# A change to a kernel

A Trainium2 kernel in raw Bass. Each change is traced through the code before it is run; then its result is given, and at the end why.

## The inputs

The reference program's inputs, by name, type and shape:

~~~text
x: float32 [6250, 128]
src: int32 [106250]
dst: int32 [106250]
edge_weight: float32 [106250]
L0_gnn_weight: float32 [256, 128]
L1_gnn_W1: float32 [257, 128]
L1_gnn_b1: float32 [128]
L1_gnn_W2: float32 [128, 128]
L1_gnn_b2: float32 [128]
L1_gnn_U1: float32 [256, 128]
L1_gnn_c1: float32 [128]
L1_gnn_U2: float32 [128, 128]
L1_gnn_c2: float32 [128]
L2_gnn_mlp_w1: float32 [256, 64]
L2_gnn_mlp_b1: float32 [64]
L2_gnn_mlp_w2: float32 [64, 1]
L2_gnn_mlp_b2: float32 [1]
L2_gnn_conv_w: float32 [128, 128]
L2_gnn_conv_b: float32 [128]
L3_gnn_Wq: float32 [128, 128]
L3_gnn_bq: float32 [128]
L3_gnn_Wk: float32 [128, 128]
L3_gnn_bk: float32 [128]
L3_gnn_Wv: float32 [128, 128]
L3_gnn_bv: float32 [128]
L3_gnn_Wskip: float32 [128, 128]
L3_gnn_bskip: float32 [128]
L3_gnn_Wbeta: float32 [384, 1]
~~~

## The kernel

This version passes the check below. Parts that the changes do not touch are left out, as marked.

~~~python
from contextlib import ExitStack
import concourse.bass as bass
from concourse import mybir
F32 = mybir.dt.float32
I32 = mybir.dt.int32
BF16 = mybir.dt.bfloat16
U8 = mybir.dt.uint8
ALU = mybir.AluOpType
ACT = mybir.ActivationFunctionType
AX = mybir.AxisListType.X
P = 128
N, E, D = 6250, 106250, 128
HID = 64
HEADS, HEAD = 4, 32
BT = 4
BE = BT * P
SLOTS = 4
DEEP = 8
PACED = 32
TILES = -(-E // (P * BT * SLOTS)) * BT * SLOTS
BATCHES = TILES // BT
EP = TILES * P
NT = -(-N // P)
# ... lines 24 to 32 stand in the diff
W3 = D + HEADS
W2 = HID + D
LO = 7
HIGH = NP // P
def need(eng, sem, n):
    eng.wait_ge(sem, n + 1)
def room(eng, sem, n, depth):
    if isinstance(n, int) and n < depth:
        return
    eng.wait_ge(sem, n - depth + 1)
def landed(eng, sems, k, r, dmas=1):
    eng.wait_ge(sems[k], 16 * dmas * (r + 1))
def stored(eng, sems, k, r, dmas=1):
    if isinstance(r, int) and r < 1:
        return
    eng.wait_ge(sems[k], 16 * dmas * r)
def pipeline(eng, count, slots, stages, first=0):
    lag_max = max(lag for lag, _ in stages)
    head = -(-(lag_max + slots) // slots)
    base, rounds = first // slots, count // slots
    def step(r0, k0, peeled):
        for lag, f in stages:
            q = k0 - lag
            k, r = q % slots, r0 + q // slots
            n = r * slots + k
            if peeled and not first <= n < count:
                continue
            f(n, k, r)
    for s in range(first, min(base + head, rounds) * slots):
        step(s // slots, s % slots, True)
    if rounds > base + head:
        with eng.Fori(base + head, rounds) as i:
            for k0 in range(slots):
                step(i, k0, False)
    for s in range(max(rounds, 0) * slots, count + lag_max):
        step(s // slots, s % slots, True)
class Phase:
    def __init__(self, nc, name):
        self.nc, self.name, self.sems, self.ctx = nc, name, [], ExitStack()
    def __enter__(self):
        return self
    def sb(self, name, shape, dtype=F32):
        return self.ctx.enter_context(self.nc.sbuf_tensor(f"{self.name}_{name}", shape, dtype))
    def ps(self, name, shape=(P, BE), dtype=F32):
        return self.ctx.enter_context(self.nc.psum_tensor(f"{self.name}_{name}", list(shape), dtype))
    def sem(self, name):
        s = self.nc.alloc_semaphore(name=f"{self.name}_{name}")
        self.sems.append(s)
        return s
    def slot_sems(self, name, count):
        return [self.sem(f"{name}{k}") for k in range(count)]
# ... lines 84 to 89 left out
class Chain:
    def __init__(self, eng, sem, per=0):
        self.eng, self.sem, self.per, self.j, self.n = eng, sem, per, 0, 0
# ... lines 93 to 99 left out
def rows(tile):
# ... lines 101 to 103 left out
def build(nc, d, out):
    with ExitStack() as ctx:
        def sb(name, shape, dtype=F32):
            return ctx.enter_context(nc.sbuf_tensor(name, shape, dtype))
        def dram(name, shape, dtype=F32):
# ... lines 109 to 112 left out
        g["src"] = sb("src", [P, TILES + SLOTS * BT], I32)
        g["x"] = sb("x", [P, NT, D])
        g["xT"] = sb("xT", [P, NT * P])
        g["side_src"] = sb("side_src", [len(SIDE_BATCHES), P], I32)
        g["last"] = sb("last", [P, NT], I32)
        g["first"] = sb("first", [P, NT], I32)
# ... lines 119 to 122 left out
        weights = {}
# ... lines 124 to 154 left out
        with ExitStack() as both:
            for name, shape, dtype in (("ew", [P, TILES], F32), ("kept_low", [P, BATCHES // SLOTS, BE], BF16), ("lane", [P, 1], F32),
                                       ("row", [P, HIGH], BF16), ("high", [P, TILES], F32)):
                g[name] = both.enter_context(nc.sbuf_tensor("c_" + name, shape, dtype))
# ... lines 159 to 163 left out
class Setup:
    def __init__(self, ph, d, g):
        self.d, self.g = d, g
        self.dst = [ph.sb(f"dst{j}", [P, TILES], I32) for j in range(3)]
        self.far = [ph.sb(f"far{j}", [P, TILES], BF16) for j in range(2)]
        self.src, self.low, self.same8 = ph.sb("src", [P, TILES], I32), ph.sb("low", [P, TILES], BF16), ph.sb("same8", [P, TILES], U8)
        self.heads, self.tails = ph.sb("heads", [1, TILES], I32), ph.sb("tails", [1, TILES + 1], I32)
        self.opens = ph.sb("opens", [1, 2, TILES], BF16)
# ... lines 172 to 178 stand in the diff
        self.loads = [
            (w["W0x"][:, :], d["L0_gnn_weight"][0:D, :]), (w["W0a"][:, :], d["L0_gnn_weight"][D:2 * D, :]),
            (max_in[:, 0:D], d["L1_gnn_W1"][0:D, :]), (max_in[:, D:2 * D], d["L1_gnn_W1"][D:2 * D, :]),
            (wide["W1w"][:, :], d["L1_gnn_W1"][2 * D:2 * D + 1, :].to_broadcast([P, D])),
            (w["W2"][:, :], d["L1_gnn_W2"]),
            (w["U1x"][:, :], d["L1_gnn_U1"][0:D, :]), (w["U1a"][:, :], d["L1_gnn_U1"][D:2 * D, :]),
            (w["U2"][:, :], d["L1_gnn_U2"]),
            (gate_in[:, 0:HID], d["L2_gnn_mlp_w1"][0:D, :]), (gate_in[:, W2:W2 + HID], d["L2_gnn_mlp_w1"][D:2 * D, :]),
            (w["M2"][:, :], d["L2_gnn_mlp_w2"]), (gate_in[:, HID:W2], d["L2_gnn_conv_w"]),
            (att_in[:, 0:D], d["L3_gnn_Wk"]), (att_in[:, D:2 * D], d["L3_gnn_Wv"]),
            (att_in[:, 2 * D:3 * D], d["L3_gnn_Wq"]), (w["Wskip"][:, :], d["L3_gnn_Wskip"]),
            (g["c1"][:, :], d["L1_gnn_c1"].rearrange("(p a) -> p a", a=1)),
            (g["b1"][:, :], d["L1_gnn_b1"].rearrange("(p a) -> p a", a=1)),
            (g["m1"][:, :], d["L2_gnn_mlp_b1"].rearrange("(p a) -> p a", a=1)),
            (wide["kvq"][:, 0:D], line(d["L3_gnn_bk"]).to_broadcast([P, D])),
            (wide["kvq"][:, D:2 * D], line(d["L3_gnn_bv"]).to_broadcast([P, D])),
            (wide["kvq"][:, 2 * D:3 * D], line(d["L3_gnn_bq"]).to_broadcast([P, D])),
            (wide["c2"][:, :], line(d["L1_gnn_c2"]).to_broadcast([P, D])),
            (wide["b2"][:, :], line(d["L1_gnn_b2"]).to_broadcast([P, D])),
            (wide["conv_b"][:, :], line(d["L2_gnn_conv_b"]).to_broadcast([P, D])),
            (wide["bskip"][:, :], line(d["L3_gnn_bskip"]).to_broadcast([P, D])),
            (wide["m2"][:, :], line(d["L2_gnn_mlp_b2"]).to_broadcast([P, 1]))]
        self.loads += [(wide["beta"][:, j * D:(j + 1) * D],
                        d["L3_gnn_Wbeta"][j * D:(j + 1) * D, :].rearrange("n a -> a n").to_broadcast([P, D])) for j in range(3)]
# ... lines 203 to 210 stand in the diff
        sp.dma_start(self.heads[:, :], d["dst_lane"][0:1, :]).then_inc(self.s_rim, 16)
        sp.dma_start(self.tails[:, 1:TILES + 1], d["dst_lane"][P - 1:P, :]).then_inc(self.s_rim, 16)
        sp.dma_start(self.tails[:, 0:1], d["dst"][0:1].rearrange("(a n) -> a n", a=1)).then_inc(self.s_rim, 16)
    def sync_rows(self, sp):
        g, d, chunk = self.g, self.d, lambda a: a.rearrange("(p i) -> p i", p=P)
        sp.wait_ge(self.s_mask, 1)
        sp.dma_start(chunk(g["same"]), g["same_c"][:, :]).then_inc(self.s_same, 16)
        sp.wait_ge(self.s_mask, 2)
        sp.dma_start(chunk(g["fresh"]), self.far[0][:, :]).then_inc(self.s_w, 16)
        sp.wait_ge(self.s_mask, 3)
        sp.dma_start(chunk(g["ends"]), self.far[1][:, :]).then_inc(self.s_w, 16)
        sp.wait_ge(self.s_mask, 4)
        sp.dma_start(chunk(g["low"]), self.low[:, :]).then_inc(self.s_w, 16)
        sp.dma_start(chunk(g["same8"]), self.same8[:, :]).then_inc(self.s_w, 16)
        for j in range(2):
            sp.wait_ge(self.s_mask, 5 + j)
            sp.dma_start(chunk(g["dst2"][j, :]), self.halves[j][:, :]).then_inc(self.s_w, 16)
        sp.wait_ge(self.s_open, 1)
        sp.dma_start(g["open"].rearrange("(a j) t -> a j t", a=1), self.opens[:, :, :]).then_inc(self.s_w, 16)
        whole = TILES // P
        sp.dma_start(g["head_of"][:, 0:whole], d["dst_lane"][0:1, 0:whole * P].rearrange("a (c p) -> p (a c)", p=P), allow_slow_non_contiguous=True).then_inc(self.s_w, 16)
        sp.dma_start(g["head_of"][0:TILES - whole * P, whole:whole + 1], d["dst_lane"][0:1, whole * P:TILES].rearrange("a p -> p a"), allow_slow_non_contiguous=True).then_inc(self.s_w, 16)
# ... lines 233 to 238 left out
        for to, a in self.loads:
# ... lines 240 to 258 left out
        gp.affine_select(out=ident[:, :], in_=ident[:, :], compare_op=ALU.not_equal, fill=1.0, base=0,
                         pattern=[[-1, P]], channel_multiplier=1).then_inc(self.s_id, 1)
    def vector_first(self, v):
        g, dst, far, half_i, halves, opens = self.g, self.dst, self.far, self.half_i, self.halves, self.opens
# ... lines 263 to 265 left out
        v.tensor_tensor(g["same_c"][:, :], dst[1][:, :], dst[0][:, :], ALU.is_equal).then_inc(self.s_mask, 1)
        link(v.tensor_tensor(far[0][:, :], dst[1][:, :], dst[0][:, :], ALU.not_equal))
        v.tensor_scalar(far[0][:, :], far[0][:, :], FAR, None, ALU.mult).then_inc(self.s_mask, 1)
        link(v.tensor_tensor(far[1][:, :], dst[1][:, :], dst[2][:, :], ALU.not_equal))
        v.tensor_scalar(far[1][:, :], far[1][:, :], FAR, None, ALU.mult).then_inc(self.s_mask, 1)
        link(v.tensor_scalar(self.src[:, :], self.src[:, :], P - 1, None, ALU.bitwise_and))
        v.tensor_copy(self.same8[:, :], g["same_c"][:, :])
        v.tensor_copy(self.low[:, :], self.src[:, :]).then_inc(self.s_mask, 1)
# ... lines 274 to 282 left out
class NodeEdges:
# ... lines 284 to 286 left out
    def __init__(self, ph, d, g):
        self.d, self.g = d, g
        self.dst, self.work = (ph.sb(n, [P, TILES], I32) for n in ("dst", "dwork"))
        self.low, self.high = g["dlow"], g["dhigh"]
        self.row_i, self.row = ph.sb("row_i", [P, P], I32), ph.ps("row", (P, BE))
        self.hot_low = [ph.sb(f"hotl{k}", [P, self.HT, P], BF16) for k in range(self.HOTS)]
        self.hot_high = [ph.sb(f"hoth{k}", [P, self.HT, HIGH], BF16) for k in range(self.HOTS)]
        self.nought, self.unit = ph.sb("nought", [P, P], BF16), ph.sb("unit", [P, P], BF16)
        self.count = ph.sb("count", [P, HIGH])
        self.upto, self.before = ph.sb("upto", [HIGH, P]), ph.sb("before", [HIGH, 1])
        self.tri = ph.sb("tri", [HIGH, HIGH])
        self.a, self.b, self.c, self.e, self.f = (ph.sb(n, [P, NT]) for n in ("ta", "tb", "tc", "te", "tf"))
        self.first_i, self.part_i, self.last_i = (ph.sb(n, [P, NT], I32) for n in ("firsti", "parti", "lasti"))
        self.zero = ph.sb("zeros", [P, BT, D])
        self.p_count, self.p_turn = ph.ps("pH", (P, BE)), ph.ps("pG", (P, BE))
        self.s_fill = ph.slot_sems("fill", SLOTS)
        (self.s_dst, self.s_iota, self.s_tri, self.s_zero, self.s_made, self.s_hot, self.s_hist, self.s_off,
         self.s_tail, self.s_link, self.s_count, self.s_cum) = (ph.sem(n) for n in ("ndst", "iota", "tri", "zero", "made", "hot",
            "hist", "offd", "tail", "link", "count", "cum"))
# ... lines 306 to 310 left out
        gp.affine_select(out=self.tri[:, :], in_=self.tri[:, :], compare_op=ALU.is_gt, fill=0.0, base=0,
                         pattern=[[1, HIGH]], channel_multiplier=-1).then_inc(self.s_tri, 1)
# ... lines 313 to 315 left out
    def sync_stage(self, sp):
        seed = self.g["seed"].rearrange("(p t) f -> p t f", p=P)
        def fill(n, k, r):
            stored(sp, self.s_fill, k, r)
            sp.dma_start(seed[:, bass.ds(n * BT, BT), :], self.zero[:, :, :]).then_inc(self.s_fill[k], 16)
        return fill
# ... lines 322 to 335 left out
    def vector_stage(self, v):
        def hot(n, k, r):
# ... lines 338 to 341 left out
            v.tensor_tensor(self.hot_high[h][:, :, :], self.row[:, 0:HIGH].unsqueeze(1).to_broadcast([P, m, HIGH]),
                            self.high[:, bass.ds(n * m, m)].unsqueeze(2).to_broadcast([P, m, HIGH]), ALU.is_equal).then_inc(self.s_hot, 1)
# ... lines 344 to 365 left out
    def vector_after(self, v):
# ... lines 367 to 402 left out
        link(v.tensor_scalar(a[:, :], a[:, :], float(-EP), None, ALU.add))
        link(v.tensor_tensor(a[:, :], a[:, :], g["has"][:, :], ALU.mult))
        link(v.tensor_scalar(a[:, :], a[:, :], float(EP), None, ALU.add))
        link(v.tensor_copy(g["first"][:, :], a[:, :]))
def edge_buffers(ph, width, depth=DEEP):
    gath = [ph.sb(f"gath{k}", [P, BT, width]) for k in range(depth)]
    return gath, ph.slot_sems("gath", depth), ph.sem("put"), ph.sem("go")
def gatherer(gp, g, table, gath, s_gath, s_put, s_go, s_free, s_pace, behind, s_copied=None):
    depth = len(gath)
    for n in range(BATCHES):
        k, r = n % depth, n // depth
        if s_copied:
            stored(gp, s_copied, k, r)
        room(gp, s_free, n, depth)
        gp.sem_inc(s_go, 1)
        for t in range(BT):
            tile = n * BT + t
            if n >= PACED and (tile - behind) % BT == 0:
                gp.wait_ge(s_pace, (tile - behind) // BT + 1)
            if t == BT - 1 and n in SIDE_BATCHES:
                gp.wait_ge(s_put, 16 * (SIDE_BATCHES.index(n) + 1))
                gp.inc_swdge_sem([s_gath[k]], [16])
                continue
# ... lines 426 to 456 stand in the diff
    return lambda n, k, r: f(n, *short(k, r))
def start_of(acc, n, k):
    return 0.0 if isinstance(n, int) and n == 0 else acc[(k - 1) % len(acc)][:, BE - 1:BE]
def edges_sum(nc, d, g):
    with Phase(nc, "L0") as ph:
        gath, s_gath, s_put, s_go = edge_buffers(ph, D)
        mask = [ph.sb(f"mask{k}", [P, BE], BF16) for k in range(SLOTS)]
        acc = [ph.sb(f"acc{k}", [P, BE]) for k in range(SLOTS)]
        back = [ph.sb(f"back{k}", [P, BT, D]) for k in range(SLOTS)]
        pT = [ph.ps(f"pT{k}") for k in range(2)]
        pB = [ph.ps(f"pB{k}") for k in range(2)]
        s_turn, s_scan, s_ret, s_back = (ph.sem(n) for n in ("turn", "scan", "ret", "back"))
        s_mask, s_out = ph.slot_sems("mask", SLOTS), ph.slot_sems("out", SLOTS)
        run = g["run"].rearrange("(p t) f -> p t f", p=P)
# ... lines 471 to 477 stand in the diff
        @block.sync
        def _(sp):
# ... lines 480 to 488 stand in the diff
        def _(gp):
            setup.pool_first(gp)
            beside.pool_before(gp)
            gp.wait_ge(setup.s_src, 16)
            gatherer(gp, g, d["x"], gath, s_gath, s_put, s_go, s_turn, s_turn, 15)
        @block.tensor
        def _(pe):
            setup.tensor_first(pe, pX)
            def turn(n, k, r):
                landed(pe, s_gath, k, r, BT)
                room(pe, s_scan, n, 2)
                for t in range(BT):
                    m = pe.transpose(pT[k % 2][:, cols(t)], gath[k][:, t, :], g["ident"][:, :])
                m.then_inc(s_turn, 1)
# ... lines 503 to 506 left out
            for first, end, parts in stretches:
                for n in parts:
# ... lines 509 to 511 left out
                    m.then_inc(s_own, 1)
                pipeline(pe, end, DEEP, [(0, turn), (2, ret)], first=first)
        @block.vector
        def _(v):
            setup.vector_first(v)
            scan = on_short(running_sum(v, pT, mask, acc, s_turn, s_mask, s_ret, s_scan))
            beside.vector_before(v)
            pipeline(v, half, DEEP, [(0, beside.vector_stage(v)), (0, scan)])
            beside.vector_after(v)
            for first, end, parts in stretches:
                for n in parts:
                    need(v, s_own, n)
                    m = len(tiles_of(n))
                    mine = g["x"][:, n * BT:n * BT + m, :]
                    v.tensor_tensor(mine, pX[0][:, 0:m * P].rearrange("p (t f) -> p t f", t=m), mine, ALU.add).then_inc(s_added, 1)
                pipeline(v, end, DEEP, [(0, scan)], first=first)
# ... lines 528 to 534 stand in the diff
        need(pe, s_acc, n)
        room(pe, s_back, n, 2)
        for t in range(BT):
            m = pe.transpose(pB[k % 2][:, cols(t)], acc[k][:, cols(t)], g["ident"][:, :])
        m.then_inc(s_ret, 1)
    return ret
def running_sum(v, pT, mask, acc, s_turn, s_mask, s_ret, s_scan):
    def scan(n, k, r):
        need(v, s_turn, n)
        landed(v, s_mask, k, r)
        room(v, s_ret, n, SLOTS)
        room(v, s_scan, n, 1)
        v.tensor_tensor_scan(acc[k][:, :], mask[k][:, :], pT[k % 2][:, :], start_of(acc, n, k), ALU.mult, ALU.add).then_inc(s_scan, 1)
    return scan
def store_rows(eng, run, back, s_back, s_out):
    def store(n, k, r):
        need(eng, s_back, n)
        eng.dma_start(run[:, bass.ds(n * BT, BT), :], back[k][:, :, :]).then_inc(s_out[k], 16)
    return store
def copy_rows(act, back, pB, s_ret, s_back, s_out):
    def copy(n, k, r):
        need(act, s_ret, n)
        stored(act, s_out, k, r)
        act.activation(rows(back[k][:, :, :]), pB[k % 2][:, :], ACT.Copy).then_inc(s_back, 1)
    return copy
def all_stored(eng, s_out):
    for k in range(len(s_out)):
        eng.wait_ge(s_out[k], 16 * BATCHES // len(s_out))
def edges_conv(nc, g, ew):
    with Phase(nc, "L2") as ph:
        slot = lambda name, shape, dtype=F32: [ph.sb(f"{name}{k}", shape, dtype) for k in range(SLOTS)]
        mask, low = [ph.sb(f"mask{k}", [P, SLOTS * BE], U8) for k in range(DEEP // SLOTS)], [None] + [ph.sb(f"low{k}", [P, BE], BF16) for k in range(1, SLOTS)]
        sent, scaled, back = (slot(n, [P, BT, D]) for n in ("sent", "scaled", "back"))
# ... lines 568 to 570 left out
        kept_low, lane, row, high = g["kept_low"], g["lane"], g["row"], g["high"]
        pT = [ph.ps(f"pT{k}") for k in range(2)]
        pB = [ph.ps(f"pB{k}") for k in range(2)]
        pL = [ph.ps(f"pL{k}") for k in range(2)]
        s_hotl, s_hoth, s_look, s_part, s_scale, s_turn, s_scan, s_ret, s_back, s_sum, s_mgo = (ph.sem(n) for n in
            ("hotl", "hoth", "look", "part", "scale", "turn", "scan", "ret", "back", "sum", "mgo"))
        s_low, s_sent, s_out = (ph.slot_sems(n, SLOTS) for n in ("low", "sent", "out"))
        s_mask = ph.slot_sems("mask", DEEP // SLOTS)
        run = g["run"].rearrange("(p t) f -> p t f", p=P)
        table = g["sent"].rearrange("(p t) f -> p t f", p=P)
        block = ph.block()
        @block.sync
        def _(sp):
            def load(n, k, r):
                room(sp, s_scale, n, SLOTS)
                sp.dma_start(sent[k][:, :, :], table[:, bass.ds(n * BT, BT), :]).then_inc(s_sent[k], 16)
            def load_mask(n, k, r):
                if k % SLOTS == 0:
                    room(sp, s_scan, n + SLOTS - 1, DEEP)
                    sp.sem_inc(s_mgo, 1)
                    sp.dma_start(mask[k // SLOTS][:, :], g["same8"][bass.ds(n * BE, SLOTS * BE)].unsqueeze(0).to_broadcast([P, SLOTS * BE])).then_inc(
# ... lines 592 to 609 left out
        def _(pe):
# ... lines 611 to 618 left out
            def turn(n, k, r):
# ... lines 620 to 623 left out
                m.then_inc(s_turn, 1)
            pipeline(pe, BATCHES, SLOTS, [(0, look), (2, turn), (4, turn_back(pe, g, acc, pB, s_scan, s_back, s_ret))])
        @block.vector
        def _(v):
# ... lines 628 to 633 left out
            def pick(n, k, r):
# ... lines 635 to 637 left out
                v.tensor_tensor(rows(part[k % 2][:, :, :]), pL[k % 2][:, 0:BT * HIGH], rows(hot_high[k][:, :, :]), ALU.mult).then_inc(s_part, 1)
# ... lines 639 to 642 left out
            def scan(n, k, r):
# ... lines 644 to 647 left out
                v.tensor_tensor_scan(acc[k % SLOTS][:, :], mask[k // SLOTS][:, k % SLOTS * BE:(k % SLOTS + 1) * BE], pT[k % 2][:, :],
                                     start_of(acc, n, k), ALU.mult, ALU.add).then_inc(s_scan, 1)
# ... lines 650 to 660 left out
def mask_load(sp, table, mask, s_mask, s_free):
    def load(n, k, r):
        room(sp, s_free, n, SLOTS)
        sp.dma_start(mask[k][:, :], table[bass.ds(n * BE, BE)].unsqueeze(0).to_broadcast([P, BE])).then_inc(s_mask[k], 16)
    return load
def edges_max(nc, d, g):
    w = g["w"]
    with Phase(nc, "L1") as ph:
        gath, s_gath, s_put, s_go = edge_buffers(ph, D)
        slot = lambda name, width=BE, dtype=F32: [ph.sb(f"{name}{k}", [P, width], dtype) for k in range(SLOTS)]
        weight = ph.sb("weight", [P, TILES])
        same, fresh = slot("same", BE, BF16), slot("fresh", BE, BF16)
        seed, sent, dest, pre, hid, acc = (slot(n) for n in ("seed", "sent", "dest", "pre", "hid", "acc"))
        back = [ph.sb(f"back{k}", [P, BT, D]) for k in range(SLOTS)]
        pA = [ph.ps(f"pA{k}") for k in range(2)]
        pS = [ph.ps(f"pS{k}") for k in range(2)]
        pM = [ph.ps(f"pM{k}") for k in range(2)]
        pB = [ph.ps(f"pB{k}") for k in range(2)]
        s_wt, s_sent, s_turn, s_turns, s_dest, s_pre, s_hid, s_msg, s_max, s_ret, s_back = (ph.sem(n) for n in
# ... lines 680 to 685 stand in the diff
        @block.sync
        def _(sp):
            sp.dma_start(weight[:, :], d["weight"]).then_inc(s_wt, 16)
# ... lines 689 to 697 stand in the diff
        @block.tensor
        def _(pe):
            def turn_seed(n, k, r):
# ... lines 701 to 705 left out
            def turn(n, k, r):
                need(pe, s_sent, n)
# ... lines 708 to 710 left out
                m.then_inc(s_turn, 1)
# ... lines 712 to 715 left out
            for n in range(NB):
                room(pe, s_kept, n, 2)
                m = len(tiles_of(n)) * P
                pe.matmul(pB[n % 2][:, 0:m], w["U1x"][:, :], g["xT"][:, n * BE:n * BE + m], start=True, stop=True).then_inc(s_own, 1)
# ... lines 720 to 722 left out
        def _(v):
            def add_weight(n, k, r):
# ... lines 725 to 729 left out
                a.then_inc(s_sent, 1)
            def spread(n, k, r):
# ... lines 732 to 735 left out
                v.tensor_tensor_scan(dest[k][:, :], same[k][:, :], pS[k % 2][:, :], start_of(dest, n, k), ALU.mult, ALU.add).then_inc(s_dest, 1)
# ... lines 737 to 741 left out
            def top(n, k, r):
                need(v, s_msg, n)
                landed(v, s_fresh, k, r)
                room(v, s_max, n, 1)
                room(v, s_ret, n, SLOTS)
                v.tensor_tensor_scan(acc[k][:, :], fresh[k][:, :], pM[k % 2][:, :], start_of(acc, n, k), ALU.add, ALU.max).then_inc(s_max, 1)
            v.wait_ge(s_wt, 16)
            pipeline(v, BATCHES, DEEP, [(0, on_short(spread)), (0, add_weight), (1, on_short(add_dest)), (3, on_short(top))])
        @block.scalar
        def _(act):
            def relu(n, k, r):
                need(act, s_pre, n)
                room(act, s_msg, n, SLOTS)
                act.activation(hid[k][:, :], pre[k][:, :], ACT.Relu, bias=g["b1"][:, 0:1]).then_inc(s_hid, 1)
            for n in range(NB):
# ... lines 757 to 764 stand in the diff
    H = slice(0, HID)
    ONE = 3 * HIGH
    with Phase(nc, "L2a") as ph:
        gath, s_gath, s_put, s_go = edge_buffers(ph, W2)
        slot = lambda name, width=BE, dtype=F32, p=HID: [ph.sb(f"{name}{k}", [p, width], dtype) for k in range(SLOTS)]
        same, seed = slot("same", BE, BF16), slot("seed", BT * HID, F32, P)
        dest, pre, hid = (slot(n) for n in ("dest", "pre", "hid"))
# ... lines 772 to 774 left out
        parts = [ph.sb(f"parts{k}", [P, GT, 3], BF16) for k in range(DEEP // SLOTS)]
# ... lines 776 to 783 left out
        row, mark_high = pG[:, 0:P], pG[:, P:P + BT * HIGH].rearrange("p (t h) -> p t h", t=BT)
        s_turn, s_turns, s_dest, s_pre, s_hid, s_dot, s_z, s_tgo, s_ew, s_iota, s_row, s_link, s_parts, s_hot, s_hist, s_deg, s_high, s_split = (
            ph.sem(n) for n in ("turn", "turns", "dest", "pre", "hid", "dot", "z", "tgo", "ew", "iota", "row", "link", "parts", "hot", "hist", "deg",
                                "high", "split"))
# ... lines 788 to 793 stand in the diff
        def _(sp):
            def load_seed(n, k, r):
                room(sp, s_turns, n, SLOTS)
                sp.dma_start(seed[k][:, :].rearrange("p (t f) -> p t f", t=BT), seeds[:, bass.ds(n * BT, BT), 0:HID]).then_inc(s_seed[k], 16)
            def load_same(n, k, r):
                room(sp, s_dest, n, SLOTS)
                sp.dma_start(same[k][:, :], g["same"][bass.ds(n * BE, BE)].unsqueeze(0).to_broadcast([HID, BE])).then_inc(s_same[k], 16)
# ... lines 801 to 808 stand in the diff
            gp.iota(row_i[:, :], [[1, P]], base=0, channel_multiplier=0).then_inc(s_iota, 1)
            gp.iota(lane_i[:, :], [[1, 1]], base=0, channel_multiplier=1).then_inc(s_iota, 1)
            gatherer(gp, g, g["tab_h"], gath, s_gath, s_put, s_go, s_turn, s_turns, 8, s_aside)
        @block.tensor
        def _(pe):
            def turn(n, k, r):
# ... lines 815 to 826 left out
                m.then_inc(s_turn, 1)
# ... lines 828 to 844 left out
        def _(v):
# ... lines 846 to 848 left out
            v.tensor_copy(row, row_i[:, :]).then_inc(s_row, 1)
            v.tensor_copy(g["row"][:, :], row_i[:, 0:HIGH])
            v.tensor_copy(g["lane"][:, :], lane_i[:, :])
            v.tensor_scalar(work[:, :], g["src"][:, 0:TILES], LO, None, ALU.arith_shift_right).then_inc(s_prep, 1)
# ... lines 853 to 859 left out
            def spread(n, k, r):
# ... lines 861 to 864 left out
                v.tensor_tensor_scan(dest[k][:, :], same[k][:, :], pS[k % 2][H, :], start_of(dest, n, k), ALU.mult, ALU.add).then_inc(s_dest, 1)
# ... lines 866 to 870 left out
            def keep(n, k, r):
                need(v, s_dot, n)
                v.tensor_copy(z[:, bass.ds(n * BT, BT)], pZ[k % 2][:, 0:BT]).then_inc(s_z, 1)
# ... lines 874 to 907 left out
        def _(act):
            def gelu(n, k, r):
# ... lines 910 to 912 left out
            def put_aside(n, k, r):
                landed(act, s_gath, k, r, BT)
                act.dma_start(aside[:, bass.ds(n * BT, BT), :], gath[k][:, :, HID:W2]).then_inc(s_aside[k], 16)
            def gate(j, k, r):
# ... lines 917 to 923 stand in the diff
GT = SLOTS * BT
GROUPS = TILES // GT
GROW = GT * HEADS
def on_groups(f):
    def stage(n, k, r):
        if k % SLOTS == SLOTS - 1:
            f(r * (DEEP // SLOTS) + k // SLOTS, k // SLOTS, r)
    return stage
def edges_attention(nc, d, g):
    rings = DEEP // SLOTS
    with Phase(nc, "L3") as ph:
        gath, s_gath, s_put, s_go = edge_buffers(ph, 2 * D)
        slot = lambda name, shape, dtype=F32, c=2: [ph.sb(f"{name}{k}", shape, dtype) for k in range(c)]
        same = slot("same", [P, BE], F32, DEEP)
# ... lines 938 to 940 left out
        back = slot("back", [P, BT, W3], F32, SLOTS)
        score, probe = slot("score", [P, GROW]), slot("probe", [P, GROW])
        fresh, ends = slot("fresh", [GROW, P], BF16), slot("ends", [GROW, P], BF16)
        top, ref, prob = (slot(n, [GROW, P]) for n in ("top", "ref", "prob"))
        diag, edge = slot("diag", [GROW, 2 * GT]), slot("edge", [P, 3, 2, GT])
        rim, den = slot("rim", [GT, 2, W3]), slot("den", [GT, 2, D])
# ... lines 947 to 952 left out
        open_ = ph.sb("open", [P, 2, TILES], BF16)
# ... lines 954 to 956 left out
        row = ph.sb("row", [GROW, 2])
        pD, pG, pP, pF = (ph.ps(n) for n in ("pD", "pG", "pP", "pF"))
        pQ, pR = [ph.ps(f"pQ{k}") for k in range(2)], [ph.ps(f"pR{k}") for k in range(2)]
        (s_lane, s_const, s_iota, s_link, s_headg, s_headw, s_dst, s_same, s_query, s_prod, s_score, s_turns, s_top, s_ref, s_diff, s_prob, s_turnp,
         s_pv, s_den, s_diag, s_rep, s_low, s_high, s_edge, s_backl, s_back, s_kept, s_gap, s_expo, s_fixed, s_turnf, s_fix, s_join, s_rest, s_tgo, s_probe, s_wide, s_sgo) = (ph.sem(n) for n in (
            "lane", "const", "iota", "link", "headg", "headw", "dst", "same", "query", "prod", "score", "turns", "top", "ref", "diff", "prob", "turnp",
            "pv", "den", "diag", "rep", "low", "high", "edge", "backl", "back", "kept", "gap", "expo", "fixed", "turnf", "fix", "join", "rest", "tgo", "probe", "wide", "sgo"))
        s_pair, s_seed, s_out = (ph.slot_sems(n, SLOTS) for n in ("pair", "seed", "out"))
        s_mask, s_fout, s_rim = (ph.slot_sems(n, 2) for n in ("mask", "fout", "rim"))
        run = g["run3"][0:EP, :].rearrange("(p t) f -> p t f", p=P)
# ... lines 967 to 972 stand in the diff
            sp.dma_start(lane_i[:, :], d["dst_lane"]).then_inc(s_lane, 16)
            sp.dma_start(open_[:, :, :], g["open"].unsqueeze(0).to_broadcast([P, 2, TILES])).then_inc(s_rest, 16)
            sp.wait_ge(s_headg, 16 * (whole + 1))
            sp.dma_start(g["seed"][0:whole * P, :].rearrange("(c p) f -> p c f", p=P), heads[:, 0:whole, :]).then_inc(s_headw, 16)
            sp.dma_start(g["seed"][whole * P:TILES, :], heads[0:odd, whole, :]).then_inc(s_headw, 16)
            sp.wait_ge(s_headw, 32)
            def load_pair(n, k, r):
                room(sp, s_dst, n, SLOTS)
                sp.dma_start(pair[k][:, :], g["dst2"][:, bass.ds(n * BE, BE)]).then_inc(s_pair[k], 16)
            def load_seed(n, k, r):
                room(sp, s_query, n, SLOTS)
                sp.dma_start(tiled(seed[k][:, :]), seeds[:, bass.ds(n * BT, BT), :]).then_inc(s_seed[k], 16)
            def load_masks(q, k, r):
                room(sp, s_ref, q, 2)
                for to, table in ((fresh, "fresh"), (ends, "ends")):
                    sp.dma_start(to[k][:, :], g[table][bass.ds(q * GT * P, GT * P)].rearrange("(t e) -> t e", e=P).unsqueeze(1).to_broadcast(
                        [GT, HEADS, P])).then_inc(s_mask[k], 16)
            def load_rims(q, k, r):
                for h in range(SLOTS):
                    sp.wait_ge(s_out[h], 16 * (q + 1))
                    sp.sem_inc(s_sgo, 1)
                room(sp, s_rep, q, 2)
                sp.sem_inc(s_sgo, 1)
                for j, first in enumerate((0, (P - 1) * TILES)):
                    sp.dma_start(rim[k][:, j, :], g["run3"][bass.ds(q * GT + first, GT), :]).then_inc(s_rim[k], 16)
# ... lines 998 to 1006 stand in the diff
        def _(gp):
            gp.iota(of_head_i[:, :], [[1, HEADS], [0, HEAD]], base=0, channel_multiplier=0).then_inc(s_iota, 1)
            gp.iota(of_tile_i[:, :], [[1, GT]], base=0, channel_multiplier=0).then_inc(s_iota, 1)
            gp.iota(row_i[:, 0:1], [[1, 1]], base=0, channel_multiplier=1).then_inc(s_iota, 1)
            for c in range(whole + 1):
                count = P if c < whole else odd
                gp.indirect_dma_start(out=heads[0:count, c, :], out_offset=None, in_=g["tab_q"],
                                      in_offset=bass.IndirectOffsetOnAxis(ap=g["head_of"][0:count, c:c + 1], axis=0)).then_inc(s_headg, 16)
            gatherer(gp, g, g["tab_kv"], gath, s_gath, s_put, s_go, s_pv, s_dst, 5)
# ... lines 1016 to 1161 left out
        def _(act):
            root = float(HEAD) ** -0.5
            def exps(q, k, r):
                need(act, s_diff, q)
                act.activation(prob[k][:, :], prob[k][:, :], ACT.Exp, scale=root).then_inc(s_prob, 1)
            def diagonal(q, k, r):
# ... lines 1168 to 1171 left out
            def keep_probs(q, k, r):
# ... lines 1173 to 1175 left out
            def weights(n, k, r):
# ... lines 1177 to 1180 left out
            def store(n, k, r):
# ... lines 1182 to 1184 left out
                act.activation(back[h][:, 0:2, :], pR[0][:, 0:2 * W3].rearrange("p (t f) -> p t f", t=2), ACT.Copy).then_inc(s_backl, 1)
                need(act, s_high, n)
                act.activation(back[h][:, 2:4, :], pR[1][:, 0:2 * W3].rearrange("p (t f) -> p t f", t=2), ACT.Copy).then_inc(s_back, 1)
                need(act, s_backl, n)
                need(act, s_back, n)
                act.dma_start(run[:, bass.ds(n * BT, BT), :], back[h][:, :, :]).then_inc(s_out[h], 16)
            def widen(q, k, r):
                landed(act, s_rim, k, r, 2)
                room(act, s_rep, q, 2)
                act.activation(den[k][:, :, :].rearrange("t j (h c) -> t j h c", h=HEADS), rim[k][:, :, D:W3].unsqueeze(3).to_broadcast(
                    [GT, 2, HEADS, HEAD]), ACT.Copy).then_inc(s_wide, 1)
            def keep_edges(q, k, r):
# ... lines 1197 to 1199 left out
            def gap_exps(q, k, r):
# ... lines 1201 to 1203 left out
            def keep_fix(q, k, r):
                need(act, s_turnf, q)
                stored(act, s_fout, k, r)
# ... lines 1207 to 1214 stand in the diff
        for lag, f in stages:
            n = s - lag
            if 0 <= n < count:
                f(n, n % slots, n // slots)
def tiles_of(n):
    return range(n * BT, min((n + 1) * BT, NT))
def by_tile(table):
    return table.rearrange("(t p) f -> p t f", p=P)
def nodes(nc, g, layer, out):
    w, wide = g["w"], g["wide"]
    last_layer = layer == 3
    width = W3 if last_layer else D
    table = g["run3"] if last_layer else g["run"]
    index = g["last3"] if last_layer else g["last"]
# ... lines 1229 to 1233 left out
def fetch_rows(gp, index, table, got, s_got, s_go):
    for n in range(NB):
        for tile in tiles_of(n):
            gp.indirect_dma_start(out=got[:, tile, :], out_offset=None, in_=table,
                                  in_offset=bass.IndirectOffsetOnAxis(ap=index[:, tile:tile + 1], axis=0)).then_inc(s_got[n], 16)
def centred(v, g, n, k, link, y, st, mv, s_var):
    first = n * BT
# ... lines 1241 to 1255 left out
def normed(act, g, n, k, y, inv, off, s_inv, s_xn):
    need(act, s_inv, n)
    first = n * BT
# ... lines 1259 to 1262 left out
def nodes_on(nc, ph, g, layer, table, index):
# ... lines 1264 to 1268 left out
    to, tw = {0: (g["tab"], D), 1: (g["tab_h"], W2), 2: (g["tab_kv"], 2 * D)}[layer]
    per = BE // fw
    ring = BT // per
    slot = lambda name, shape, dtype=F32: [ph.sb(f"{name}{k}", shape, dtype) for k in range(NSLOTS)]
# ... lines 1273 to 1288 left out
     s_pad, s_cgo, s_pre, s_plus, s_own, s_root, s_kept) = (ph.sem(n) for n in ("go", "gz", "agg", "turn", "aT", "u", "uT", "y", "sum", "var", "std", "inv", "xn", "turnx", "xnT", "tab",
                                         "comb", "link", "eps", "part", "pad", "cgo", "pre", "plus", "own", "root", "kept"))
# ... lines 1291 to 1320 left out
    def _(sp):
        def store(n, k, r):
# ... lines 1323 to 1330 left out
    def _(pe):
# ... lines 1332 to 1358 left out
        def tables(n, k, r):
            need(pe, s_xnT, n)
            for j in range(banks(n)):
                if n >= 1:
                    pe.wait_ge(s_own if layer == 1 else s_comb, bank_at(n - 1) + j + 1)
                for t in range(j * per, min((j + 1) * per, count(n))):
                    first = (t - j * per) * fw
# ... lines 1366 to 1441 left out
    def _(act):
# ... lines 1443 to 1446 left out
        def relu(n, k, r):
# ... lines 1448 to 1450 left out
        def own(n, k, r):
# ... lines 1452 to 1462 left out
        def keep_tables(n, k, r):
# ... lines 1464 to 1467 left out
            for j in range(banks(n)):
# ... lines 1469 to 1472 left out
                if layer == 1:
                    first = n * BT + j * per
# ... lines 1475 to 1479 left out
def nodes_out(nc, ph, g, out, table, index):
    wide = g["wide"]
    slot = lambda name, shape: [ph.sb(f"{name}{k}", shape) for k in range(BT)]
# ... lines 1483 to 1487 left out
    s_go, s_att, s_part, s_sum, s_var, s_std, s_inv, s_xn, s_link, s_eps, s_out = (ph.sem(n) for n in (
# ... lines 1489 to 1498 left out
    def _(sp):
        parts = 0
        for n in range(NB):
            need(sp, s_xn, n)
            whole = len([t for t in tiles_of(n) if (t + 1) * P <= N])
# ... lines 1504 to 1545 left out
    def _(act):
        def gate(n, k, r):
# ... lines 1548 to 1565 left out
def kernel(**inputs):
# ... lines 1567 to 1573 left out
    src = _np.zeros((EP + SLOTS * BE,), _np.int32)
    src[:E] = inputs["src"]
    dst = _np.full((EP + 2,), N, _np.int32)
    dst[0] = -1
# ... lines 1578 to 1596 left out
~~~

## The check

Each version is built for the chip and then run in the instruction-level simulator with its race detector on. The run must end, and the outputs must be finite and agree with the reference within bounds. A version can fail by a data race, a semaphore race, a deadlock, NaN or inf, wrong values, a read of memory that it has not written, or a refusal by the build. The simulator fills memory that was never written with NaN and refuses most reads of bytes that still belong to an earlier tile.

## Change 1, to the kernel above

~~~diff
--- before.py
+++ after.py
@@ -24,9 +24,10 @@
 NP = NT * P
 NB = -(-NT // BT)
 NSLOTS = 3
-SIDE_ROWS = 5
-SIDE_STEPS = -(-P // SIDE_ROWS)
-SIDE_BATCHES = range(SIDE_STEPS + 2, BATCHES, SIDE_STEPS)
+SYNC_ROWS, SCALAR_ROWS = 5, 4
+SYNC_BATCHES = range(28, BATCHES, 26)
+SCALAR_BATCHES = range(46, BATCHES, 32)
+SIDE_BATCHES = sorted([*SYNC_BATCHES, *SCALAR_BATCHES])
 COMBS = 7
 FAR = -3.0e38
 EPS = 1e-5
@@ -172,7 +173,7 @@
         self.half_i = [ph.sb(f"half_i{j}", [P, TILES], I32) for j in range(2)]
         self.halves = [ph.sb(f"half{j}", [P, TILES], BF16) for j in range(2)]
         (self.s_src, self.s_dst, self.s_w, self.s_x, self.s_same, self.s_id, self.s_mask, self.s_tp, self.s_tc, self.s_link,
-         self.s_rim, self.s_open, self.s_side_src) = (ph.sem(n) for n in ("src", "dst", "w", "x", "same", "id", "mask", "tp", "tc", "slink", "rim", "open", "sidesrc"))
+         self.s_rim, self.s_open) = (ph.sem(n) for n in ("src", "dst", "w", "x", "same", "id", "mask", "tp", "tc", "slink", "rim", "open"))
         w, wide = g["w"], g["wide"]
         max_in, gate_in, att_in = g["follow"]
         line = lambda a: a.rearrange("(a n) -> a n", a=1)
@@ -203,8 +204,6 @@
     def sync_first(self, sp):
         d, chunk = self.d, lambda a: a.rearrange("(p i) -> p i", p=P)
         sp.dma_start(self.g["src"][:, :], d["src"]).then_inc(self.s_src, 16)
-        by_side = d["src_row"].rearrange("(a b p) -> a b p", b=SIDE_STEPS * BT, p=P)
-        sp.dma_start(self.g["side_src"][:, :], by_side[1:1 + len(SIDE_BATCHES), 3 * BT - 1, :]).then_inc(self.s_side_src, 16)
         for j in range(3):
             sp.dma_start(self.dst[j][:, :], chunk(d["dst"][j:j + EP])).then_inc(self.s_dst, 16)
         sp.dma_start(self.src[:, :], chunk(d["src_row"])).then_inc(self.s_dst, 16)
@@ -426,31 +425,47 @@
             gp.indirect_dma_start(out=gath[k][:, t, :], out_offset=None, in_=table,
                                   in_offset=bass.IndirectOffsetOnAxis(ap=g["src"][:, tile:tile + 1], axis=0)).then_inc(s_gath[k], 16)
 class SideRows:
-    def __init__(self, nc, ph, g, table, gath, s_put, s_free, s_copied=None):
-        self.nc, self.src, self.table, self.gath, self.s_put, self.s_free, self.s_copied = nc, g["side_src"], table, gath, s_put, s_free, s_copied
-        self.rows = [ph.sb(f"side{k}", [P, gath[0].shape[2]]) for k in range(2)]
-        self.s_rows = ph.slot_sems("side", SLOTS)
-    def fetch(self, sp, n):
-        j, i = divmod(n, SIDE_STEPS)
-        if j >= len(SIDE_BATCHES):
+    def __init__(self, nc, ph, g, table, width, s_free, engine, each, batches):
+        self.nc, self.table, self.s_free, self.engine, self.each, self.batches = nc, table, s_free, engine, each, batches
+        self.first = len(SYNC_BATCHES) if batches is SCALAR_BATCHES else 0
+        self.src, name = g["side_src"], "scal" if batches is SCALAR_BATCHES else "sync"
+        self.rows = [ph.sb(f"{name}_rows{k}", [P, width]) for k in range(2)]
+        self.s_rows = ph.slot_sems(name, SLOTS)
+    def fetch(self, eng, n):
+        j, i = divmod(n, -(-P // self.each))
+        if j >= len(self.batches):
             return
         if i == 0 and j >= 2:
-            sp.wait_ge(self.s_free, SIDE_BATCHES[j - 2] + 1)
-        first, end = i * SIDE_ROWS, min((i + 1) * SIDE_ROWS, P)
+            eng.wait_ge(self.s_free, self.batches[j - 2] + 1)
+        first, end, line = i * self.each, min((i + 1) * self.each, P), self.first + j
         _, row = self.nc.values_load_multi_w_load_instructions(
-            self.src[j:j + 1, first:end], engines=[mybir.EngineType.SP], min_val=0, max_val=N - 1,
+            self.src[line:line + 1, first:end], engines=[self.engine], min_val=0, max_val=N - 1,
             skip_runtime_bounds_check_because="src holds numbers of nodes, as the reference's own indexing needs")
         for p in range(first, end):
-            sp.dma_start(self.rows[j % 2][p:p + 1, :], self.table[bass.ds(row[p - first], 1), :]).then_inc(self.s_rows[j % SLOTS], 16)
-    def put(self, sp, n):
-        if n not in SIDE_BATCHES:
-            return
-        j, k, r = SIDE_BATCHES.index(n), n % len(self.gath), n // len(self.gath)
-        sp.wait_ge(self.s_rows[j % SLOTS], 16 * P * (j // SLOTS + 1))
-        room(sp, self.s_free, n, len(self.gath))
-        if self.s_copied:
-            stored(sp, self.s_copied, k, r)
-        sp.dma_start(self.gath[k][:, BT - 1, :], self.rows[j % 2][:, :]).then_inc(self.s_put, 16)
+            eng.dma_start(self.rows[j % 2][p:p + 1, :], self.table[bass.ds(row[p - first], 1), :]).then_inc(self.s_rows[j % SLOTS], 16)
+    def whole(self, eng, n):
+        j = self.batches.index(n)
+        eng.wait_ge(self.s_rows[j % SLOTS], 16 * P * (j // SLOTS + 1))
+        return self.rows[j % 2]
+class Sides:
+    def __init__(self, nc, ph, g, table, gath, s_put, s_free, s_copied=None):
+        self.gath, self.s_put, self.s_free, self.s_copied = gath, s_put, s_free, s_copied
+        width = gath[0].shape[2]
+        self.sync = SideRows(nc, ph, g, table, width, s_free, mybir.EngineType.SP, SYNC_ROWS, SYNC_BATCHES)
+        self.scalar = SideRows(nc, ph, g, table, width, s_free, mybir.EngineType.Activation, SCALAR_ROWS, SCALAR_BATCHES)
+    def sync_stage(self, sp):
+        def stage(n, k, r):
+            if n in SIDE_BATCHES:
+                rows_in = (self.sync if n in SYNC_BATCHES else self.scalar).whole(sp, n)
+                slot, turn = n % len(self.gath), n // len(self.gath)
+                room(sp, self.s_free, n, len(self.gath))
+                if self.s_copied:
+                    stored(sp, self.s_copied, slot, turn)
+                sp.dma_start(self.gath[slot][:, BT - 1, :], rows_in[:, :]).then_inc(self.s_put, 16)
+            self.sync.fetch(sp, n)
+        return stage
+    def scalar_stage(self, act):
+        return lambda n, k, r: self.scalar.fetch(act, n)
 def short(k, r):
     return k % SLOTS, r * (DEEP // SLOTS) + k // SLOTS
 def on_short(f):
@@ -471,7 +486,8 @@
         pX = [ph.ps("pX"), pT[1]]
         setup, beside = Setup(ph, d, g), NodeEdges(ph, d, g)
         half = beside.STEPS
-        s_own, s_added = ph.sem("own"), ph.sem("added")
+        s_own, s_added, s_side_src = ph.sem("own"), ph.sem("added"), ph.sem("sidesrc")
+        sides = Sides(nc, ph, g, d["x"], gath, s_put, s_turn)
         turns = [half + j * 2 * DEEP for j in range(5)] + [BATCHES]
         stretches = [(turns[j], turns[j + 1], range(3 * j, min(3 * j + 3, NB))) for j in range(5)]
         block = ph.block()
@@ -480,9 +496,12 @@
             setup.sync_first(sp)
             beside.sync_before(sp)
             setup.sync_rows(sp)
-            load, fill, side = mask_load(sp, g["same"], mask, s_mask, s_scan), beside.sync_stage(sp), SideRows(nc, ph, g, d["x"], gath, s_put, s_turn)
-            sp.wait_ge(setup.s_side_src, 16)
-            steps(BATCHES, SLOTS, [(0, load), (0, fill), (0, lambda n, k, r: side.put(sp, n)), (0, lambda n, k, r: side.fetch(sp, n))])
+            load, fill = mask_load(sp, g["same"], mask, s_mask, s_scan), beside.sync_stage(sp)
+            for i, n in enumerate([*SYNC_BATCHES, *SCALAR_BATCHES]):
+                tile = n * BT + BT - 1
+                sp.dma_start(g["side_src"][i:i + 1, :], d["src_row"][tile * P:(tile + 1) * P].rearrange("(a p) -> a p", a=1)).then_inc(s_side_src, 16)
+            sp.wait_ge(s_side_src, 16 * len(SIDE_BATCHES))
+            steps(BATCHES, SLOTS, [(0, load), (0, fill), (0, sides.sync_stage(sp))])
             beside.all_filled(sp)
             setup.sync_last(sp)
         @block.gpsimd
@@ -528,7 +547,8 @@
         @block.scalar
         def _(act):
             setup.scalar_first(act, pX)
-            pipeline(act, BATCHES, SLOTS, [(2, copy_rows(act, back, pB, s_ret, s_back, s_out)), (2, store_rows(act, run, back, s_back, s_out))])
+            act.wait_ge(s_side_src, 16 * len(SIDE_BATCHES))
+            steps(BATCHES, SLOTS, [(2, copy_rows(act, back, pB, s_ret, s_back, s_out)), (2, store_rows(act, run, back, s_back, s_out)), (0, sides.scalar_stage(act))])
             all_stored(act, s_out)
 def turn_back(pe, g, acc, pB, s_acc, s_back, s_ret):
     def ret(n, k, r):
@@ -680,6 +700,7 @@
             ("wt", "sent", "turn", "turns", "dest", "pre", "hid", "msg", "max", "ret", "back"))
         s_same, s_fresh, s_seed, s_out = (ph.slot_sems(n, SLOTS) for n in ("same", "fresh", "seed", "out"))
         s_own, s_kept = ph.sem("own"), ph.sem("kept")
+        sides = Sides(nc, ph, g, g["tab"], gath, s_put, s_sent)
         run = g["run"].rearrange("(p t) f -> p t f", p=P)
         seeds = g["seed"].rearrange("(p t) f -> p t f", p=P)
         block = ph.block()
@@ -689,9 +710,8 @@
             def load_seed(n, k, r):
                 room(sp, s_turns, n, SLOTS)
                 sp.dma_start(seed[k][:, :].rearrange("p (t f) -> p t f", t=BT), seeds[:, bass.ds(n * BT, BT), :]).then_inc(s_seed[k], 16)
-            side = SideRows(nc, ph, g, g["tab"], gath, s_put, s_sent)
             steps(BATCHES, SLOTS, [(0, load_seed), (0, mask_load(sp, g["same"], same, s_same, s_dest)),
-                                   (2, mask_load(sp, g["fresh"], fresh, s_fresh, s_max)), (0, lambda n, k, r: side.put(sp, n)), (0, lambda n, k, r: side.fetch(sp, n))])
+                                   (2, mask_load(sp, g["fresh"], fresh, s_fresh, s_max)), (0, sides.sync_stage(sp))])
         @block.gpsimd
         def _(gp):
             gatherer(gp, g, g["tab"], gath, s_gath, s_put, s_go, s_sent, s_turns, 7)
@@ -757,8 +777,8 @@
                 need(act, s_own, n)
                 m = len(tiles_of(n)) * P
                 act.activation(g["xT"][:, n * BE:n * BE + m], pB[n % 2][:, 0:m], ACT.Identity, bias=g["c1"][:, 0:1]).then_inc(s_kept, 1)
-            pipeline(act, BATCHES, SLOTS, [(1, relu), (4, copy_rows(act, back, pB, s_ret, s_back, s_out)),
-                                           (4, store_rows(act, run, back, s_back, s_out))])
+            steps(BATCHES, SLOTS, [(1, relu), (4, copy_rows(act, back, pB, s_ret, s_back, s_out)),
+                                   (4, store_rows(act, run, back, s_back, s_out)), (0, sides.scalar_stage(act))])
             all_stored(act, s_out)
 def edges_gate(nc, g, ew):
     w = g["w"]
@@ -788,6 +808,7 @@
         s_same, s_seed = (ph.slot_sems(n, SLOTS) for n in ("same", "seed"))
         s_aside, s_kept, s_prep = ph.slot_sems("aside", DEEP), ph.sem("kept"), ph.sem("prep")
         aside = g["sent"].rearrange("(p t) f -> p t f", p=P)
+        sides = Sides(nc, ph, g, g["tab_h"], gath, s_put, s_turn, s_aside)
         seeds = g["seed"].rearrange("(p t) f -> p t f", p=P)
         block = ph.block()
         @block.sync
@@ -801,8 +822,7 @@
             def keep_low(n, k, r):
                 if k == 0:
                     sp.dma_start(g["kept_low"][:, r:r + 1, :], g["low"][n * BE:(n + 1) * BE].unsqueeze(0).unsqueeze(0).to_broadcast([P, 1, BE])).then_inc(s_kept, 16)
-            side = SideRows(nc, ph, g, g["tab_h"], gath, s_put, s_turn, s_aside)
-            steps(BATCHES, SLOTS, [(0, load_seed), (0, load_same), (2, keep_low), (0, lambda n, k, r: side.put(sp, n)), (0, lambda n, k, r: side.fetch(sp, n))])
+            steps(BATCHES, SLOTS, [(0, load_seed), (0, load_same), (2, keep_low), (0, sides.sync_stage(sp))])
             sp.wait_ge(s_kept, 16 * BATCHES // SLOTS)
         @block.gpsimd
         def _(gp):
@@ -917,7 +937,7 @@
                 need(act, s_z, (j + 1) * SLOTS - 1)
                 at = bass.ds(j * GT, GT)
                 act.activation(ew[:, at], z[:, at], ACT.Sigmoid, bias=g["wide"]["m2"][:, 0:1]).then_inc(s_ew, 1)
-            pipeline(act, BATCHES, DEEP, [(0, put_aside), (0, on_short(gelu)), (4, on_groups(gate))])
+            steps(BATCHES, DEEP, [(0, put_aside), (0, on_short(gelu)), (4, on_groups(gate)), (0, sides.scalar_stage(act))])
             act.wait_ge(s_deg, 2)
             act.activation(deg[:, :], deg[:, :], ACT.Sqrt).then_inc(s_deg, 1)
             all_stored(act, s_aside)
@@ -967,6 +987,7 @@
         seeds = g["seed"].rearrange("(p t) f -> p t f", p=P)
         tiled = lambda a: a.rearrange("p (t f) -> p t f", t=BT)
         whole, odd = TILES // P, TILES % P
+        sides = Sides(nc, ph, g, g["tab_kv"], gath, s_put, s_pv)
         block = ph.block()
         @block.sync
         def _(sp):
@@ -998,9 +1019,8 @@
             def store_fix(q, k, r):
                 need(sp, s_fix, q)
                 sp.dma_start(g["run3"][bass.ds(q * GT + EP, GT), :], fix[k][:, :]).then_inc(s_fout[k], 16)
-            side = SideRows(nc, ph, g, g["tab_kv"], gath, s_put, s_pv)
             steps(BATCHES, DEEP, [(0, on_short(load_pair)), (0, on_short(load_seed)), (0, on_groups(load_masks)), (12, on_groups(load_rims)), (19, on_groups(store_fix)),
-                                  (0, lambda n, k, r: side.put(sp, n)), (0, lambda n, k, r: side.fetch(sp, n))])
+                                  (0, sides.sync_stage(sp))])
             for k in range(2):
                 sp.wait_ge(s_fout[k], 16 * GROUPS // 2)
         @block.gpsimd
@@ -1207,8 +1227,8 @@
                 act.activation(fix[k][:, 0:D], pG[0:GT, P:2 * P], ACT.Copy)
                 act.activation(fix[k][:, D:W3], pG[0:GT, 2 * P:3 * P:HEAD], ACT.Copy).then_inc(s_fix, 1)
             act.wait_ge(s_const, 4)
-            pipeline(act, BATCHES, DEEP, [(2, on_groups(exps)), (3, on_groups(diagonal)), (3, on_groups(keep_probs)), (6, weights), (7, store), (9, on_groups(widen)), (10, on_groups(keep_edges)),
-                                          (11, on_groups(gap_exps)), (15, on_groups(keep_fix))])
+            steps(BATCHES, DEEP, [(2, on_groups(exps)), (3, on_groups(diagonal)), (3, on_groups(keep_probs)), (6, weights), (7, store), (9, on_groups(widen)), (10, on_groups(keep_edges)),
+                                  (11, on_groups(gap_exps)), (15, on_groups(keep_fix)), (0, sides.scalar_stage(act))])
             all_stored(act, s_out)
 def steps(count, slots, stages):
     for s in range(count + max(lag for lag, _ in stages)):
~~~

### Trace

1. The hunks, in order.
- Constants: SYNC_BATCHES, SCALAR_BATCHES and a sorted SIDE_BATCHES replace one range. This resizes `side_src` and changes which batches `gatherer` leaves to side DMAs.
- Setup: `s_side_src` and its single strided load are removed.
- SideRows: takes an engine, a row count, and a batch list; `put` becomes `whole`. Sides is new: two SideRows per phase, both put by sync on the one `s_put`.
- L0: new `s_side_src`, one DMA per side batch, a wait on sync and on scalar, and scalar moves from `pipeline` to `steps`.
- L1, L2a, L3: a Sides each, scalar unrolled with `scalar_stage` last at lag 0.

2. Numbers. TILES = 52*16 = 832, BATCHES = 208. SYNC_BATCHES = 28, 54, 80, 106, 132, 158, 184 (7). SCALAR_BATCHES = 46, 78, 110, 142, 174, 206 (6). Sorted SIDE_BATCHES = 28, 46, 54, 78, 80, 106, 110, 132, 142, 158, 174, 184, 206 (13). `side_src` is [13, 128]. Scalar lines are 7+j, at most 12, so they are in bounds.

3. Are the contents of `side_src` right? Row i holds tile n*4+3 for n in `[*SYNC_BATCHES, *SCALAR_BATCHES]`. Sync line j and scalar line 7+j match that order. The old form gave tile 104(1+j)+11 = 4(28+26j)+3, the same tiles. The last source tile is 827, below 832. Both reading engines wait for 16*13 = 208, the total of all increments, so completion order among the 13 DMAs does not matter. Closed.

4. Do all 128 rows arrive before a put? Sync: 26 steps of 5, the last covering 125..127; batch 28 has its rows issued in steps 0..25. Scalar: 32 steps of 4; batch 46 in steps 0..31, batch 78 in 32..63, batch 206 in 160..191. From step 192 j = 6 and `fetch` returns. `whole` waits for 16*128*(j//4+1) on `s_rows[j % 4]`: 2048, then 4096 for j = 4, 5 and, in sync's list, 6. Each is a full count.

5. Can `rows[j % 2]` be overwritten too early? Scalar j = 2 begins at step 64 and waits `s_free >= 47`. In L0 that is turn of batch 46, which waited for `s_gath[6]`; that count includes `inc_swdge_sem`, issued after gp waited on `s_put`. The put had then read the rows, provided the `s_put` wait really stands for that put. The reuse of `s_rows[0]` by j = 4 comes after `s_free >= 111`, far behind sync's wait for j = 0. The ordering closes apart from the proviso on `s_put`.

6. Deadlock between sync and scalar? Sync step 32j+46 needs scalar step 32j+31, a margin of 15. In L3 scalar `widen` for group q runs at step 4q+12 and needs rims that sync issues at step 4q+15, so scalar needs sync 3 steps ahead at most. `keep_fix` at 4q+18 needs the store of group q-2 at sync step 4q+14. In L2a `put_aside` at step n needs the gather of n, whose side put sync makes at step n, its rows needing scalar step n-15. Sync's `stored(sp, s_aside, 6, 5)` at n = 46 needs the aside of batch 38, scalar step 38, which does not wait on sync step 46. No cycle is visible. L0's added scalar wait stands after `scalar_first`, so nothing that helper supplies is held back.

7. Is scalar's new work legal? Its load names EngineType.Activation, and plain DMAs from ACT are HWDGE. Its sources are DRAM tables and its destinations SBUF rows, one partition each. `steps` keeps the lags and the order of the former stages, with integer n. The growth in SBUF is two [P, width] tiles, 2 KiB per partition in L3; the total cannot be formed because allocations are left out.

8. Now the shared `s_put`. Waits, on gp: `gp.wait_ge(s_put, 16 * (SIDE_BATCHES.index(n) + 1))`. Increments, on sync: `sp.dma_start(self.gath[slot][:, BT - 1, :], rows_in[:, :]).then_inc(self.s_put, 16)`. Before each put stands `room(sp, self.s_free, n, len(self.gath))`, that is `s_free >= n - 7`.
- The old spacing was 26: put 54 waited for `s_free >= 47`, which implies batch 28 was consumed, hence that its put had landed and gp's wait was over. One put was in flight at a time.
- New 28 to 46: `s_free >= 39`, ordered. 46 to 54: `s_free >= 47`, just covering batch 46, ordered. 54 to 78: `>= 71`, ordered.
- 78 to 80: put 80 waits for `s_free >= 73`, batches through 72. Batch 78 is not covered.

9. Does something else order put 80 after gp's wait for 78? Between them sync runs the later stages of step 78, step 79 and the loads of step 80. In L0, `mask_load` at step 80 has `room(sp, s_scan, 80, 4)`, `s_scan >= 77`, which covers batches through 76 only. `fill` waits on its own DMA slots. `sync.fetch` at 78 (j = 3, i = 0) waits `s_free >= 55`; 79 has i = 1 and no wait. `whole` for 80 waits for row DMAs issued in steps 52..77. The put's slots differ (6 and 0), so `stored` on a slot would not join them, and L0 passes none. Nothing orders the pair.

10. Consequence at 78. Index 3, so gp waits for `s_put >= 64`. The three earlier puts gave 48. Put 78 and put 80 can both be in flight, each adding up to 16 in pieces. The Trainium skill's DMA page says two DMAs in flight that share one semaphore let early completions of the later fill the count for the earlier, and that completion is not FIFO per issuing engine. So 64 can be reached with part of batch 78's last tile not landed; gp then adds 16 to `s_gath[6]` and PE may transpose `gath[6][:, 3, :]` with stale partitions. The wait can be met by different increments.

11. Other pairs: 106 to 110, put 110 waits `s_free >= 103`, which does not cover batch 106; in L0 `mask_load` at step 110 does, with `s_scan >= 107`. 80 to 106 waits 99; 110 to 132 waits 125; 132 to 142 waits 135; 142 to 158 waits 151; 158 to 174 waits 167; 174 to 184 waits 177; 184 to 206 waits 199. All cover their predecessor. The fault recurs in L1, L2a and L3 through the same code; in L3 `room(sp, s_dst, 80, 4)` also covers only batch 76.

12. Weighing. Indices, row counts, scalar progress and row reuse close. The unordered pair 78/80 on `s_put` is met first, in L0, and holds in the ordering graph whatever the timing. The data race on `gath[6]` follows from that wait, so the semaphore is the more direct report; stale values come only on some schedules. The forecast is a semaphore race on `s_put`.

Verdict before the run: it fails with a semaphore race (chance of passing: 8 in 100).

### Result

The version failed with a semaphore race.

~~~text
SemaphoreRace: SP (I-3264) increments semaphore 108:L0_put from 64 to 80 and is not ordered after Pool (I-8574)'s wait for it >= 64, which can be met by SP (I-3180) (incremented it to 64) and also by this update: on hardware the wait may pass after either.
~~~

## Trying a fix

Steps 8 to 10 found this fault. SP I-3180, the put of batch 78, takes `L0_put` to 64; I-3264, the put of batch 80, takes it to 80 unordered after Pool I-8574's wait for 64. Separate put semaphores for the two batch lists also cure pair 106/110 and later phases, keeping every chosen batch.

~~~diff
--- before.py
+++ after.py
@@ -406,5 +406,5 @@
 def edge_buffers(ph, width, depth=DEEP):
     gath = [ph.sb(f"gath{k}", [P, BT, width]) for k in range(depth)]
-    return gath, ph.slot_sems("gath", depth), ph.sem("put"), ph.sem("go")
+    return gath, ph.slot_sems("gath", depth), ph.slot_sems("put", 2), ph.sem("go")
 def gatherer(gp, g, table, gath, s_gath, s_put, s_go, s_free, s_pace, behind, s_copied=None):
     depth = len(gath)
@@ -420,5 +420,6 @@
                 gp.wait_ge(s_pace, (tile - behind) // BT + 1)
             if t == BT - 1 and n in SIDE_BATCHES:
-                gp.wait_ge(s_put, 16 * (SIDE_BATCHES.index(n) + 1))
+                side = 0 if n in SYNC_BATCHES else 1
+                gp.wait_ge(s_put[side], 16 * ((SYNC_BATCHES, SCALAR_BATCHES)[side].index(n) + 1))
                 gp.inc_swdge_sem([s_gath[k]], [16])
                 continue
@@ -462,5 +463,5 @@
                 if self.s_copied:
                     stored(sp, self.s_copied, slot, turn)
-                sp.dma_start(self.gath[slot][:, BT - 1, :], rows_in[:, :]).then_inc(self.s_put, 16)
+                sp.dma_start(self.gath[slot][:, BT - 1, :], rows_in[:, :]).then_inc(self.s_put[0 if n in SYNC_BATCHES else 1], 16)
             self.sync.fetch(sp, n)
         return stage
~~~

On one put semaphore the puts now stand 26 or 32 batches apart, while `room` before each covers batches through n-8. So each increment follows Pool's wait for the previous put on that semaphore. Counts restart per list: at most 112 for sync and 96 for scalar. Each of the four phases needs one more semaphore. The main risk is a fault in the scalar row fetches of a later phase, hidden by the stop in L0; the orderings recounted there appear closed. Chance of passing: 86 in 100.

The patched version passed the check.

The run confirms that splitting the puts into two semaphores clears the reported race and shows no later fault in the simulator; the patched version was not run on a chip. The patch cures the fault in both close pairs and every phase that uses `gatherer`. It gives up neither a chosen batch nor an overlap, at the price of one semaphore a phase.

## Why change 1 failed

The rule behind the message is this: an increment that can also meet a wait must be ordered after that wait, or after the increments that it counted. Before the change the even spacing, wider than the slot depth, gave that order through `room`. A chip would be exposed too (not run): the Trainium skill's DMA page lets the later DMA's early completions fill the count, so part of a batch's rows could be stale.

The trace in hindsight. The forecast before the first run was right. Steps 8 and 9 decided it and hold, and step 10's counts agree with the message. The first run settles that one pair in L0 is unordered. It does not test the pair 106/110, or the stale read of `gath[6]`, which step 12 ties to some schedules; both come from the shared semaphore. The patched version has neither, since the two batches of each close pair now use different semaphores. Its pass also settles for the simulator the progress between sync and scalar in step 6, which leaned on left-out helpers.

To carry over. When a second series of DMAs is merged into a list that shares one counting semaphore, recompute the smallest gap between neighbours against the slot depth: here each put's free-slot wait has to cover the batch of the put before it, unless another wait orders it after Pool's wait or after the earlier put's completion.
